# A change to a kernel

A Trainium2 kernel in raw Bass. Each change is traced through the code before it is run; then its result is given, and at the end why.

## The inputs

From the reference program:

~~~python
kernel_name = 'mk_audio_tower_d1_tok_audfeat1024_r4_31e672'
~~~

The reference program's inputs, by name, type and shape:

~~~text
x: float32 [32, 375, 80]
L0_tok_W1: float32 [640, 256]
L0_tok_b1: float32 [256]
L0_tok_W2: float32 [256, 256]
L0_tok_b2: float32 [256]
L0_tok_gamma: float32 [256]
L0_tok_beta: float32 [256]
L0_attn_kernel: float32 [3, 16, 256, 64]
L0_attn_WO: float32 [1, 1024, 256]
L0_ffn_shared_up: float32 [1, 256, 1024]
L0_ffn_shared_down: float32 [1, 1024, 256]
L0_ffn_routed_up: float32 [8, 256, 1024]
L0_ffn_routed_down: float32 [8, 1024, 256]
L0_ffn_router_w: float32 [256, 8]
~~~

## The kernel

This version passes the check below. Parts that the changes do not touch are left out, as marked.

~~~python
from contextlib import ExitStack
import concourse.bass as bass
from concourse import mybir
ALU = mybir.AluOpType
ACT = mybir.ActivationFunctionType
F32 = mybir.dt.float32
F32R = mybir.dt.float32r
I32 = mybir.dt.int32
U32 = mybir.dt.uint32
AX = mybir.AxisListType.X
P = 128
EPS = 1e-5
# ... lines 13 to 21 left out
def ge(eng, s, value):
    if not (isinstance(value, int) and value <= 0):
        eng.wait_ge(s, value)
# ... lines 25 to 47 left out
def audio_tower_kernel(nc, x, W1, b1, W2, b2, gamma, beta, qkv_w, WO, sh_up, sh_down, rt_up, rt_down, router_w, out):
# ... lines 49 to 51 left out
    SL = 1 + (L + STRIDE - (L - FRAMES) % STRIDE - FRAMES) // STRIDE
    FG = SL + 1
    TP = SL
    HD = W2.shape[1]
    MC = HD // P
    GB = 4
    NG = B // GB
    N = GB * TP
    R = 124
    C = N // R
    NC = NG * C
    PITCH = C * P
    assert C * R == N and W2.shape[1] == 2 * P
    _, H, _, DH = qkv_w.shape
    NJ = H // 2
    SCALE = 1.0 / (DH * DH * H)
    F = sh_up.shape[2]
    FC = F // P
# ... lines 70 to 75 left out
    ln_out = nc.dram_tensor("ln_out", (NG, P, 2, MC * N), F32).ap()
    slots = nc.dram_tensor("slots", (E * CAP + P, HD), F32).ap()
    y_rows = nc.dram_tensor("y_rows", ((TT + 1) * WIDE, HD), F32).ap()
    with ExitStack() as ctx:
        def sb(c, name, shape, dt=F32):
            return c.enter_context(nc.sbuf_tensor(name, shape, dt))
        def ps(c, name, shape, dt=F32):
            return c.enter_context(nc.psum_tensor(name, shape, dt))
# ... lines 84 to 87 left out
        wB = sb(ctx, "wB", [P, 2, 4096], F32R)
        ident = sb(ctx, "ident", [P, P])
        zero_c = sb(ctx, "zero_c", [P, 1])
        unit_c = sb(ctx, "unit_c", [P, 1])
        half3_c = sb(ctx, "half3_c", [P, 1])
        root_consts = lambda n: (unit_c[0:n, 0:1], half3_c[0:n, 0:1])
        bn_scale = sb(ctx, "bn_scale", [P, MC])
        bn_shift = sb(ctx, "bn_shift", [P, MC])
        p_q = sb(ctx, "p_q", [R, 2, NC])
        slot_q = sb(ctx, "slot_q", [R, 2, NC])
        tiles_i = sb(ctx, "tiles_i", [1, 4, E], I32)
        limits = sb(ctx, "limits", [R, MAXK - 1])
        turn_at = sb(ctx, "turn_at", [R, 2, MAXK - 1])
        def hidden(g, m):
            return h_s[:, bass.ds(g, 1), m, 0:N].rearrange("p o n -> p (o n)")
        def h_rows(g, lo=0, hi=C * HD):
            return h_s[0:R, bass.ds(g, 1), :, :].rearrange("p o m n -> p (o m n)")[:, lo:hi]
        def by_rows(t):
            return t.rearrange("p (c r) -> p c r", r=P)[:, :, 0:R]
        def by_chunk(t):
            return t.rearrange("p (c r) -> p c r", r=R)
        def h_chunk(g, c):
            return h_rows(g, c * HD, (c + 1) * HD)
        with ExitStack() as c:
            XW = 3 * P
            TK = FG
            PAD = TK + 2
            N1 = (GB - 1) * PAD + TK
            raw_s = sb(c, "raw_s", [P, 7, HD])
            raw_w = sb(c, "raw_w", [P, 4096])
            w1 = sb(c, "w1", [P, 2, 5, HD], F32R)
            w2 = sb(c, "w2", [P, 2, MC, HD], F32R)
            b1c = sb(c, "b1c", [P, MC])
            b2c = sb(c, "b2c", [P, MC])
# ... lines 122 to 127 stand in the diff
            stats = sb(c, "stats", [P, MC, NG, 6])
            mv = sb(c, "mv", [P, MC, 2])
            bn_t = sb(c, "bn_t", [P, 2, MC])
            tr_ps = ps(c, "tr_ps", [P, 2, 4, P])
            l1_ps = ps(c, "l1_ps", [P, MC, 512])
            l2_ps = ps(c, "l2_ps", [P, MC, 512])
            ident_zero = sem(c, "ident_zero")
            consts = sem(c, "consts")
            edge_pad = sem(c, "edge_pad")
            grp_pad = [sem(c, "grp_pad_%d" % i) for i in range(2)]
            warmed = sem(c, "act_warmed")
            w_in = [sem(c, "w_in_%d" % i) for i in range(4)]
            vec_in = sem(c, "vec_in")
            w_hi = sem(c, "w12_hi")
            w_lo = sem(c, "w12_lo")
            attn_in = [sem(c, "attn_in_%d" % i) for i in range(4)]
            attn_hi = sem(c, "attn_hi")
            attn_lo = sem(c, "attn_lo")
            x_in = [sem(c, "x_in_%d" % i) for i in range(2)]
            turned = sem(c, "turned")
            grp_hi = sem(c, "grp_hi")
            grp_lo = sem(c, "grp_lo")
            l1_done = sem(c, "l1_done")
            l1_relu = sem(c, "l1_relu")
            l1_hi = sem(c, "l1_hi")
            l1_split = sem(c, "l1_split")
            l2_done = sem(c, "l2_done")
            l2_relu = sem(c, "l2_relu")
            bn_seen = sem(c, "bn_seen")
            v_chain = sem(c, "v_chain")
            block = c.enter_context(nc.Block())
            X_LOADS = 5
            TAPS = ((0, 0), (1, 0), (2, 0), (0, 1), (1, 1))
# ... lines 161 to 232 left out
            def _(pe):
                def turn(g, b):
                    if b == 0:
                        pe.wait_ge(x_in[g % 2], (g // 2 + 1) * X_LOADS * 16)
                    if g > 0:
                        pe.wait_ge(grp_lo, g * GB + (b - 1))
                    for q in range(3):
                        to = tr_ps[:, b % 2, q, 0:FG] if g > 0 else first_bank(b)[:, q, :]
                        ins = pe.transpose(to, frames[:, g % 2, b, q * P:(q + 1) * P],
                                           ident[0:FG, 0:FG])
                    ins.then_inc(turned, 1)
                def layer1(g, m):
                    pe.wait_ge(grp_lo, (g + 1) * GB)
                    ge(pe, l1_relu, (g - 1) * MC + (m + 1))
                    k = 0
                    for tap, (q, s) in enumerate(TAPS):
                        if g == 0 and m == 0:
                            pe.wait_ge(w_lo, tap + 1)
                        for wp, dp in PASSES:
                            ins = pe.matmul(l1_ps[:, m, 0:N1], w1[:, wp, tap, m * P:(m + 1) * P],
                                            grp[g % 2][:, dp, q, :, :].rearrange("p b t -> p (b t)")[:, s:s + N1],
                                            start=(k == 0), stop=(k == 14))
                            k += 1
                    ins.then_inc(l1_done, 1)
                def layer2(g):
                    if g == 0:
                        pe.wait_ge(w_lo, 7)
                    pe.wait_ge(l1_split, (g + 1) * MC)
                    for m in range(MC):
                        ge(pe, l2_relu, (g - 1) * MC + (m + 1))
                        k = 0
                        for q in range(MC):
                            for wp, dp in PASSES:
                                ins = pe.matmul(l2_ps[:, m, 0:N], w2[:, wp, q, m * P:(m + 1) * P], t1s[:, dp, q, :],
# ... lines 267 to 278 stand in the diff
                            if q == 1:
                                ins.then_inc(l2_done, 1)
                pe.wait_ge(consts, 2)
                for _ in range(32):
                    pe.transpose(tr_ps[:, 1, 3, :], ident[:, :], ident[:, :])
                for b in range(GB):
                    turn(0, b)
                layer1(0, 0)
                turn(1, 0)
                turn(1, 1)
# ... lines 289 to 300 stand in the diff
                    layer1(g, 1)
                layer2_by_inputs(NG - 1)
                for _ in range(22):
                    pe.matmul(l1_ps[:, 0, 0:N], w2[:, HI, 0, 0:P], t1s[:, HI, 0, :], start=True, stop=True)
            @block.scalar
            def _(act):
                def turned_hi(g, b):
                    act.wait_ge(turned, g * GB + (b + 1))
                    if b == 0:
                        ge(act, l1_done, (g - 1) * MC)
                        if g < 2:
                            act.wait_ge(grp_pad[g], 1)
                    at = tr_ps[:, b % 2, 0:3, 0:FG] if g > 0 else first_bank(b)
                    act.activation(grp[g % 2][:, HI, :, b, 0:FG], at, ACT.Copy).then_inc(grp_hi, 1)
                def relu1(g, m):
                    ge(act, l1_split, (g - 1) * MC + (m + 1))
                    act.wait_ge(l1_done, g * MC + (m + 1))
                    act.activation(t1[:, m, :].rearrange("p (b t) -> p b t", b=GB),
                                   l1_ps[:, m, 0:GB * PAD].rearrange("p (b t) -> p b t", b=GB)[:, :, 0:SL], ACT.Relu,
                                   bias=b1c[:, m:m + 1]).then_inc(l1_relu, 1)
                def relu2(g, m):
                    act.wait_ge(l2_done, g * MC + (m + 1))
                    act.activation(hidden(g, m), l2_ps[:, m, 0:N], ACT.Relu, bias=b2c[:, m:m + 1]).then_inc(l2_relu, 1)
                def attn_part(k):
                    act.wait_ge(attn_in[k % 4], 16 * (1 if k < 4 else 1 + ATTN_LOADS[k]))
                    w = (wA, wB)[k // 4]
                    act.activation(w[:, HI, quarter(k)], raw_w[:, quarter(k)], ACT.Copy).then_inc(attn_hi, 1)
                act.wait_ge(edge_pad, 1)
                load_edges(act, 0)
                act.wait_ge(consts, 1)
                act.activation(b1c[:, 0:1], zero_c[:, :], ACT.Copy).then_inc(warmed, 1)
                act.wait_ge(warmed, 1)
                for v, t in ((b1, b1c), (b2, b2c), (gamma, gam), (beta, bet)):
                    act.dma_start(t[:, :].unsqueeze(2), v.rearrange("(c p o) -> p c o", p=P, o=1),
# ... lines 335 to 365 left out
            def _(dve):
# ... lines 367 to 371 left out
                def split1(g, m):
                    ge(dve, l2_done, g * MC)
# ... lines 374 to 378 left out
                def count(g, m):
                    dve.wait_ge(l2_relu, g * MC + (m + 1))
# ... lines 381 to 391 left out
                for q in range(7):
                    dve.wait_ge(w_hi, q + 1)
                    to, hi_part = ((w1[:, i, q, :] if q < 5 else w2[:, i, q - 5, :]) for i in (LO, HI))
                    dve.tensor_tensor(to, raw_s[:, q, :], hi_part, ALU.subtract).then_inc(w_lo, 1)
                chain = Chain(dve, v_chain)
                for g in range(NG):
                    if g > 0:
                        attn_part(g - 1)
                        split1(g - 1, 1)
                    if g + 1 < NG:
                        turned_lo(g + 1, 0)
                        turned_lo(g + 1, 1)
                    if g > 0:
                        count(g - 1, 0)
                        count(g - 1, 1)
                    split1(g, 0)
                    if g + 1 < NG:
                        turned_lo(g + 1, 2)
                        turned_lo(g + 1, 3)
                attn_part(NG - 1)
                split1(NG - 1, 1)
                count(NG - 1, 0)
                count(NG - 1, 1)
                dve.wait_ge(bn_seen, NG * MC)
                for m in range(MC):
                    ins = dve.bn_aggr(mv[:, m, :], stats[:, m, :, :].rearrange("p g s -> p (g s)"))
                chain.then(ins)
                dve.tensor_scalar(bn_t[:, 0, :], mv[:, :, 1], EPS, -0.5, ALU.add, ALU.mult)
                chain.then(dve.tensor_scalar(bn_t[:, 1, :], mv[:, :, 1], EPS, None, ALU.add))
                chain.then(seed(dve, bn_scale[:, :], bn_t[:, 1, :]))
                for step in range(9):
                    chain.then(fused_newton(dve, step, bn_scale[:, :], bn_t[:, 0, :], bn_t[:, 1, :]))
                dve.wait_ge(vec_in, 64)
                chain.then(dve.scalar_tensor_tensor(out=bn_scale[:, :], in0=bn_scale[:, :], scalar=ROOT_UNIT, in1=gam[:, :],
                                                    op0=ALU.mult, op1=ALU.mult))
                chain.then(dve.tensor_tensor(bn_shift[:, :], mv[:, :, 0], bn_scale[:, :], ALU.mult))
# ... lines 428 to 434 stand in the diff
        row_mv = [sb(ctx, "row_mv%d" % i, [R, C, 2]) for i in (1, 2)]
        row_h = [sb(ctx, "row_h%d" % i, [R, C]) for i in (1, 2)]
        row_t = [sb(ctx, "row_t%d" % i, [R, C]) for i in (1, 2)]
        row_r = [sb(ctx, "row_r%d" % i, [R, C]) for i in (1, 2)]
        sx = sb(ctx, "sx", [P, 2, MC, N], F32R)
        split2 = sb(ctx, "split2", [P, 2, MC, N], F32R)
        rw = sb(ctx, "rw", [P, MC, E])
        rw_s = sb(ctx, "rw_s", [P, MC, 2, E], F32R)
        small = [R, C, E]
        ex = sb(ctx, "ex", small)
        tops = sb(ctx, "tops", small)
        top_i = sb(ctx, "top_i", small, U32)
        idx = sb(ctx, "idx", [R, C, 2])
        mask = sb(ctx, "mask", [R, 2, C, E])
        both = sb(ctx, "both", [R, C + 1, E], F32R)
        rank = sb(ctx, "rank", small)
        pick = sb(ctx, "pick", [R, 2, C, E])
        slot_f = sb(ctx, "slot_f", [R, 2, C])
        slot_now = sb(ctx, "slot_now", [R, 2, C], U32)
        row_mx = sb(ctx, "row_mx", [R, C])
        row_sum = sb(ctx, "row_sum", [R, C])
        next_row = sb(ctx, "next_row", [R, E])
        numbers = sb(ctx, "numbers", [R, E])
        line_rest = sb(ctx, "line_rest", [P, 8])
        before_w = sb(ctx, "before_w", [R, R], F32R)
# ... lines 460 to 465 stand in the diff
        filled = [sem(ctx, "filled_act"), sem(ctx, "filled_dve")]
        taken = [sem(ctx, "taken_act"), sem(ctx, "taken_dve")]
        h_added = sem(ctx, "h_added")
        affine = sem(ctx, "affine")
        affine_half = sem(ctx, "affine_half")
        rows_seen = sem(ctx, "rows_seen")
        z_there = sem(ctx, "z_there")
        moments_there = sem(ctx, "moments_there")
        tables_clear = sem(ctx, "tables_clear")
        tables_set = sem(ctx, "tables_set")
        y_cleared = sem(ctx, "y_cleared")
        rows_free = sem(ctx, "rows_free")
        sums_there = sem(ctx, "sums_there")
        rows_there = sem(ctx, "rows_there")
        kept = sem(ctx, "kept")
        turned_there = sem(ctx, "turned_there")
        split_done = sem(ctx, "split_done")
        ln = [{k: sem(ctx, "ln%d_%s" % (i + 1, k)) for k in ("chain", "out", "hi")} for i in range(2)]
        stored = sem(ctx, "stored")
        logits_shifted = sem(ctx, "logits_shifted")
        logits_exp = sem(ctx, "logits_exp")
        masks_done = sem(ctx, "masks_done")
        slots_set = sem(ctx, "slots_set")
        scattered = sem(ctx, "scattered")
        cleared = sem(ctx, "cleared")
        slots_known = sem(ctx, "slots_known")
        probs_there = sem(ctx, "probs_there")
        sending = sem(ctx, "sending")
        r_chain = sem(ctx, "r_chain")
        sh_hi = sem(ctx, "sh_hi")
        sh_lo = sem(ctx, "sh_lo")
        up_done = sem(ctx, "up_done")
        warmed = sem(ctx, "warmed")
        sx_in = sem(ctx, "sx_in")
        raw_sh = ExitStack()
        raw2 = sb(raw_sh, "raw2", [P, 4096])
        raw2_in = sem(ctx, "raw2_in")
        with ExitStack() as c:
            NU = 2 * NJ
            VW = 4 * P
            SH_PARTS = 8
            xg = sb(c, "xg", [P, 2, MC, N], F32R)
            qT = sb(c, "qT", [P, 2, N])
            kT = sb(c, "kT", [P, 2, N])
            v_rows = sb(c, "v_rows", [TP, 2, GB, VW])
            prob = sb(c, "prob", [TP, 4, 4, TP])
            probT = sb(c, "probT", [TP, 4, 4 * TP])
            pair_rest = sb(c, "pair_rest", [P, 16])
            oT = sb(c, "oT", [P, 2, 2, C * P], F32R)
            zeros = sb(c, "zeros", [P, HD], F32R)
            mx = sb(c, "mx", [TP, 2, 4])
# ... lines 517 to 524 stand in the diff
            rw_in = sem(c, "rw_in")
            rw_hi = sem(c, "rw_hi")
            rw_lo = sem(c, "rw_lo")
            scores_done = sem(c, "scores_done")
            max_done = sem(c, "max_done")
            shifted = sem(c, "shifted")
            exp_done = sem(c, "exp_done")
            sum_done = sem(c, "sum_done")
            recip_done = sem(c, "recip_done")
            scaled = sem(c, "scaled")
            turned = sem(c, "p_turned")
            turned_out = sem(c, "p_turned_out")
            pv_done = sem(c, "pv_done")
            o_hi = sem(c, "o_hi")
            o_lo = sem(c, "o_lo")
            wo_done = sem(c, "wo_done")
            block = c.enter_context(nc.Block())
            def tiles(kind):
                ahead, behind = kind != "last", kind != "first"
                t = ["q1", "k1", "v00", "v01"] + ["p10"] * ahead + ["q2", "k2", "v02"] + ["p11"] * ahead + ["v03", "q3", "k3"]
                t += ["v10", "q4", "k4", "v11", "q5", "k5", "v12"] + ["z20", "z21"] * behind + ["q6", "k6"]
                t += ["logits"] * behind + ["v13", "q7", "k7"] + ["z10", "z11", "q0"] * ahead + ["rank"] * behind
                return t + ["k0"] * ahead
            def bank_of(tile):
                if tile[0] in "vz":
                    return int(tile[2]) % 2
                return 1 if tile[0] == "k" or tile == "p11" else 0
            SERIES = {"start": ["p10", "p11", "z10", "z11", "q0", "k0"], "drain": ["z20", "z21", "logits", "rank"]}
            SERIES.update({kind: tiles(kind) for kind in ("first", "middle", "last")})
            def number(g, tile, back=0):
                bank = bank_of(tile)
                series = {kind: [t for t in ts if bank_of(t) == bank] for kind, ts in SERIES.items()}
                size = {kind: len(ts) for kind, ts in series.items()}
                before = size["start"] + size["first"]
# ... lines 559 to 571 left out
            def begin(pe, g, tile):
                ge(pe, taken[bank_of(tile)], number(g, tile) - 1)
# ... lines 574 to 616 left out
            def hi(act, g, i, m, n):
# ... lines 618 to 626 left out
                act.activation(to[:, HI, m, :], pj_ps[:, m, 0:N], ACT.Copy).then_inc(ln[i]["hi"], 1)
# ... lines 628 to 631 left out
            def moments(dve, g, i, n):
                ge(dve, ln[i]["chain"], n * LN_STEPS)
# ... lines 634 to 642 left out
            def spread(dve, i, n):
                dve.wait_ge(ln[i]["chain"], n * LN_STEPS + 1)
                ge(dve, ln[i]["out"], n)
# ... lines 646 to 677 left out
            def lo(dve, g, i, m, n):
                dve.wait_ge(ln[i]["hi"], n * MC + (m + 1, 2 - m)[i])
                to, z = (xg, split2)[i], pj_ps[:, m, 0:N]
# ... lines 681 to 692 left out
            def route(dve, n, step, at=None):
# ... lines 694 to 736 left out
                elif step == "slots":
                    dve.tensor_reduce(slot_f[:, :, :], pick[:, :, :, :], AX, ALU.add).then_inc(slots_known, 1)
                    ge(dve, scattered, n * (2 * C * 16))
# ... lines 740 to 770 left out
            def shared_up(pe, to, f):
                k = 0
                for m in range(MC):
                    for wp, dp in PASSES:
                        at = m * F + f * P
                        ins = pe.matmul(to, wS[:, wp, at:at + P], sx[:, dp, m, :], start=(k == 0), stop=(k == 5))
                        k += 1
                ins.then_inc(up_done, 1)
# ... lines 779 to 787 left out
            def _(sp):
# ... lines 789 to 792 left out
                sp.dma_start(raw2[:, 2048:4096].rearrange("p (c n) -> p c n", c=FC),
# ... lines 794 to 809 left out
            def _(pe):
                def v_tile(g, tile):
# ... lines 812 to 814 left out
                    for m in range(MC):
                        for dp, wp in PASSES:
                            at = m * 1024 + jj * VW
                            ins = pe.matmul(pj_ps[0:TP, b % 2, 0:VW], xg[:, dp, m, b * TP:(b + 1) * TP],
# ... lines 819 to 821 left out
                def qk_tile(g, tile):
# ... lines 823 to 825 left out
                    for m in range(MC):
                        if tile == "q0" and m == 1:
                            pe.wait_ge(taken[1], number(g, "z11"))
                        for wp, dp in PASSES:
                            at = m * 2048 + t * 1024 + j * P
                            ins = pe.matmul(pj_ps[:, t, 0:N], wA[:, wp, at:at + P], xg[:, dp, m, :],
# ... lines 832 to 834 left out
                def scores(g, j):
                    for t in range(2):
                        pe.wait_ge(taken[t], number(g, "qk"[t] + str(j), back=0 if j else 1))
                    ge(pe, shifted, g * NU + 2 * j)
                    for b in range(GB):
                        cols = slice(b * TP, (b + 1) * TP)
# ... lines 841 to 845 left out
                def turn(g, u):
                    ge(pe, turned_out, g * NU + u)
                    pe.wait_ge(scaled, g * NU + (u + 1))
                    for i in range(4):
                        ins = pe.transpose(t_ps[:, i * TP:(i + 1) * TP], prob[:, u % 4, i, :], ident[0:TP, 0:TP])
                    ins.then_inc(turned, 1)
                def values(g, j):
# ... lines 853 to 855 left out
                    pe.wait_ge(turned_out, g * NU + 2 * (j + 1))
                    ge(pe, o_lo, g * NJ + j)
                    for b in range(GB):
                        cols = slice(b * TP, (b + 1) * TP)
                        for h in range(2):
                            at = (j % 4) * P + h * DH
                            ins = pe.matmul(o_ps[h * DH:(h + 1) * DH, cols], v_rows[:, j // 4, b, at:at + DH],
                                            probT[:, (2 * j + h) % 4, cols], start=True, stop=True)
                    ins.then_inc(pv_done, 1)
                def output(g, j, cs=range(C)):
                    pe.wait_ge(o_lo, g * NJ + (j + 1))
                    if j == 0:
                        ge(pe, h_added, g)
# ... lines 869 to 877 left out
                def group(g, behind, ahead):
                    V = {0: "v00", 1: "v01", 2: "v02", 3: "v03", 5: "v10", 7: "v11", 8: "v12", 11: "v13"}
                    for p in range(NJ):
# ... lines 881 to 890 left out
                        elif behind:
                            turn(g - 1, NU + 2 * p - 3)
# ... lines 893 to 914 left out
                        elif behind:
                            turn(g - 1, NU - 2)
# ... lines 917 to 929 left out
                        pe.matmul(y_ps[:, 0, :], wB[:, HI, 0:P], wA[:, HI, 0:512], start=True, stop=True)
                def start():
                    rows_tile(pe, -1, 0, 0)
                    rows_tile(pe, -1, 1, 0)
                    spin(15)
                    for c in range(C):
                        pe.wait_ge(z_there, c + 1)
                        for m in range(MC):
                            if c == 0:
                                begin(pe, -1, "z1%d" % m)
                            ins = pe.transpose(pj_ps[:, m, c * R:(c + 1) * R], z_rows[:, c, m * P:(m + 1) * P], ident[0:R, 0:R])
                            if c == C - 1:
                                ins.then_inc(filled[m], 1)
                    pe.wait_ge(rw_lo, 1)
                    pe.wait_ge(ring_zero, 1)
                    pe.wait_ge(tri_set, 2)
                    spin(3)
                    qk_tile(-1, "q0")
                    qk_tile(-1, "k0")
                def drain():
                    g = NG - 1
                    turn(g, NU - 3)
                    pe.wait_ge(sx_in, 16)
                    pe.wait_ge(sh_lo, SH_PARTS)
                    pe.wait_ge(shifted, NG * NU - 1)
                    shared_up(pe, sc_ps[:, 0, 0:N], 0)
                    output(g, NJ - 3)
                    turn(g, NU - 2)
                    values(g, NJ - 2)
                    turn(g, NU - 1)
                    pe.wait_ge(shifted, NG * NU)
                    shared_up(pe, sc_ps[:, 1, 0:N], 1)
                    output(g, NJ - 2)
# ... lines 963 to 968 stand in the diff
                def take(g, tile):
                    act.wait_ge(filled[0], number(g, tile))
                def take_q(g, j, n):
                    take(g, "q%d" % j)
                    ge(act, scores_done, n * NJ + (j - 1))
                    act.activation(qT[:, j % 2, :], pj_ps[:, 0, 0:N], ACT.Copy).then_inc(taken[0], 1)
                def take_k(g, j, n):
                    act.wait_ge(filled[1], number(g, "k%d" % j))
                    ge(act, scores_done, n * NJ + (j - 1))
                    act.activation(kT[:, j % 2, :], pj_ps[:, 1, 0:N], ACT.Copy).then_inc(taken[1], 1)
                def take_v(g, tile):
                    jj, b = int(tile[1]), int(tile[2])
                    take(g, tile)
                    ge(act, pv_done, g * NJ + 4 * (jj - 1))
                    act.activation(v_rows[:, jj, b, :], pj_ps[0:TP, 0, 0:VW], ACT.Copy).then_inc(taken[0], 1)
                def normalise_batch(n):
                    if not (isinstance(n, int) and n == 0):
                        act.wait_ge(filled[1], number(n - 1, "p11", back=1))
                    for m in range(MC):
                        ins = act.activation(hs[:, m, :], hidden(n, m), ACT.Identity,
                                             bias=bn_shift[:, m:m + 1], scale=bn_scale[:, m:m + 1])
                    ins.then_inc(affine, 1)
                def exps(g, u):
                    act.wait_ge(shifted, g * NU + (u + 1))
                    act.activation(prob[:, u % 4, :, 0:SL], prob[:, u % 4, :, 0:SL], ACT.Exp, scale=SCALE
                                   ).then_inc(exp_done, 1)
                def take_turned(g, u):
                    act.wait_ge(turned, g * NU + (u + 1))
                    ge(act, pv_done, g * NJ + (u // 2 - 1))
                    act.activation(probT[:, u % 4, :], t_ps[:, 0:4 * TP], ACT.Copy).then_inc(turned_out, 1)
                def take_o(g, j):
                    act.wait_ge(pv_done, g * NJ + (j + 1))
                    ge(act, wo_done, g * NJ + (j - 1))
                    act.activation(by_rows(oT[:, j % 2, HI, :]), by_chunk(o_ps[:, 0:N]), ACT.Copy).then_inc(o_hi, 1)
                def group(g, behind, ahead):
                    V = {0: "00", 2: "02", 5: "10", 8: "12"}
                    for p in range(NJ):
# ... lines 1006 to 1013 left out
                        elif behind:
                            take_turned(g - 1, NU + 2 * p - 3)
# ... lines 1016 to 1032 left out
                        elif p == 0 and behind:
                            take_turned(g - 1, NU - 2)
# ... lines 1035 to 1057 left out
                def drain():
                    g = NG - 1
                    take_turned(g, NU - 3)
                    take_turned(g, NU - 2)
                    take_o(g, NJ - 2)
                    take_turned(g, NU - 1)
# ... lines 1064 to 1067 left out
            def _(dve):
                def take(g, tile):
                    dve.wait_ge(filled[1], number(g, tile))
                def take_v(g, tile):
                    jj, b = int(tile[1]), int(tile[2])
                    take(g, tile)
                    ge(dve, pv_done, g * NJ + 4 * (jj - 1))
                    dve.tensor_copy(v_rows[:, jj, b, :], pj_ps[0:TP, 1, 0:VW]).then_inc(taken[1], 1)
# ... lines 1076 to 1081 left out
                def shift(g, u):
                    dve.wait_ge(scores_done, g * NJ + (u // 2 + 1))
                    s4 = s_ps[:, u % 2, 0:4 * TP].rearrange("p (i t) -> p i t", i=4)[:, :, 0:SL]
                    dve.tensor_reduce(mx[:, u % 2, :], s4, AX, ALU.max).then_inc(max_done, 1)
                    ge(dve, turned, g * NU + (u - 3))
                    dve.wait_ge(max_done, g * NU + (u + 1))
                    dve.tensor_tensor(prob[:, u % 4, :, 0:SL], s4, mx[:, u % 2, :].unsqueeze(2).broadcast_to([TP, 4, SL]),
                                      ALU.subtract).then_inc(shifted, 1)
                def total(g, u):
                    dve.wait_ge(exp_done, g * NU + (u + 1))
                    ge(dve, scaled, g * NU + (u - 1))
                    dve.tensor_reduce(sm[:, u % 2, :], prob[:, u % 4, :, 0:SL], AX, ALU.add).then_inc(sum_done, 1)
                    dve.wait_ge(sum_done, g * NU + (u + 1))
                    dve.reciprocal(rc[:, u % 2, :], sm[:, u % 2, :]).then_inc(recip_done, 1)
                def take_o(g, j):
                    dve.wait_ge(o_hi, g * NJ + (j + 1))
                    dve.tensor_tensor(by_rows(oT[:, j % 2, LO, :]), by_chunk(o_ps[:, 0:N]), by_rows(oT[:, j % 2, HI, :]),
# ... lines 1099 to 1188 left out
            def _(pool):
                THIRDS = (range(1, 6), range(6, 10), range(10, ROOT_STEPS))
                def shared_part(q, low):
                    cols = slice(q * 512, (q + 1) * 512)
                    if not low:
                        pool.wait_ge(raw2_in, 32)
                        pool.tensor_tensor(wS[:, HI, cols], raw2[:, cols], zero_c[:, 0:1].broadcast_to([P, 512]), ALU.add
                                           ).then_inc(sh_hi, 1)
                    else:
                        pool.wait_ge(sh_hi, q + 1)
                        pool.tensor_tensor(wS[:, LO, cols], raw2[:, cols], wS[:, HI, cols], ALU.subtract).then_inc(sh_lo, 1)
                def group(g, behind, ahead, scattering=True):
                    for u in range(NU):
                        pool.wait_ge(recip_done, g * NU + (u + 1))
                        p = prob[:, u % 4, :, 0:SL]
                        pool.tensor_tensor(p, p, rc[:, u % 2, :].unsqueeze(2).broadcast_to([TP, 4, SL]), ALU.mult
# ... lines 1205 to 1228 left out
                    pool.tensor_tensor(rw_s[:, :, LO, :], rw[:, :, :], rw_s[:, :, HI, :], ALU.subtract).then_inc(rw_lo, 1)
                    for k in range(1, MAXK):
                        pool.memset(limits[:, k - 1:k], float(k * P))
                    a, b = turn_at[:, 0, :], turn_at[:, 1, :]
                    pool.memset(turn_at[:, :, 0:6], 0.0)
                    pool.memset(a[:, 6:], 1.0)
                    pool.memset(b[:, 6:], -1.0).then_inc(tables_clear, 1)
                    pool.wait_ge(tables_clear, 1)
                    pool.memset(a[:, 7::3], -1.0)
                    pool.memset(b[:, 7::3], 2.0)
                    pool.memset(b[:, 4:5], 1.0)
                    pool.memset(b[:, 5:6], 0.0).then_inc(tables_set, 1)
                start()
                group(0, False, True, False)
                group(1, True, True, False)
                with pool.Fori(2, NG - 1) as g:
                    group(g, True, True)
                group(NG - 1, True, False)
        raw_sh.close()
        with ExitStack() as c:
            G1 = 3
            YR = 8
            raw = sb(c, "raw", [P, 4096])
            half_pair = sb(c, "half_pair", [P, 16])
            rows_in = sb(c, "rows_in", [P, 3, HD])
            rx = sb(c, "rx", [P, 2, MC, WIDE], F32R)
            act_s = sb(c, "act_s", [P, 2, FC, WIDE], F32R)
            rows_out = sb(c, "rows_out", [P, 3, HD])
            found = sb(c, "found", [R, E])
            over = sb(c, "over", [R, 3, E, MAXK - 1])
            tiles_f = sb(c, "tiles_f", [R, 4, E])
            edges = sb(c, "edges", [R, 3, E])
            jumps = sb(c, "jumps", [R, 3, E])
# ... lines 1262 to 1268 stand in the diff
            v_chain = sem(c, "t_chain")
            gelu_done = sem(c, "gelu_done")
            act_hi = sem(c, "act_hi")
            act_lo = sem(c, "act_lo")
            dn_done = sem(c, "dn_done")
            summed = sem(c, "summed")
            w0_in = sem(c, "w0_in")
            w0_hi = sem(c, "w0_hi")
            w0_lo = sem(c, "w0_lo")
            w_in = sem(c, "w_in")
            w_hi = sem(c, "w_hi")
            w_split = sem(c, "w_split")
            rows_loaded = sem(c, "rows_loaded")
            xt_done = sem(c, "rxt_done")
            x_hi = sem(c, "rx_hi")
            x_lo = sem(c, "rx_lo")
            rup_done = sem(c, "rup_done")
            ract_hi = sem(c, "ract_hi")
            rgelu_done = sem(c, "rgelu_done")
            ract_lo = sem(c, "ract_lo")
            rdn_done = sem(c, "rdn_done")
            y_out = sem(c, "y_out")
            y_stored = sem(c, "y_stored")
            rows_ready = sem(c, "rows_ready")
            m_chain = sem(c, "m_chain")
            act_rest = sem(c, "act_rest")
            dn_clear = sem(c, "dn_clear")
            y_at_set = sem(c, "y_at_set")
            gathered = [sem(c, "gathered_%d" % b) for b in range(YR)]
            last_first = sem(c, "last_first")
            first = sem(c, "first")
            combined = sem(c, "combined")
            out_done = sem(c, "out_done")
# ... lines 1302 to 1304 left out
            def up_bank(f, width):
                return (sc_ps if f % 4 < 2 else up2_ps)[:, f % 2, 0:width]
# ... lines 1307 to 1329 left out
            def _(pool):
# ... lines 1331 to 1338 left out
                def fetch(n, par, up, down):
                    w = weights[par]
                    pool.dma_start(raw[:, 0:2048].rearrange("p (c n) -> p c n", c=MC), up).then_inc(w_in, 16)
                    pool.dma_start(raw[:, 2048:4096].rearrange("p (c n) -> p c n", c=FC), down).then_inc(w_in, 16)
# ... lines 1343 to 1377 left out
            def _(sp):
                SPLIT = ((0, 112), (112, R))
                out_rows = out.rearrange("b s n -> (b s) n")
                def store_out(g, chunks=range(C)):
                    sp.wait_ge(combined, g * C + chunks[-1] + 1)
                    sp.wait_ge(summed, g * C + chunks[-1] + 1)
                    to = out_rows[g * N:(g + 1) * N, :].rearrange("(c p) n -> p c n", p=R)[:, chunks[0]:chunks[-1] + 1, :]
# ... lines 1385 to 1389 left out
                sp.dma_start(raw[:, 2048:4096].rearrange("p (c n) -> p c n", c=FC),
                             rt_down[0].rearrange("(c p) n -> p c n", p=P)).then_inc(w0_in, 16)
                sp.wait_ge(up_done, FC)
                load_split(sp, 1)
                store_split(sp, LN)
                for g in range(2, G1):
                    sp.wait_ge(up_done, g * FC)
# ... lines 1397 to 1418 left out
            def _(pe):
                def up(w, g, fs=range(FC)):
                    if fs[0] == 0:
                        pe.wait_ge(sx_in, (g + 1) * 16)
                    for f in fs:
                        if f >= 4 or not (isinstance(g, int) and g == 0):
                            pe.wait_ge(act_lo, g * FC + (f - 3))
                        k = 0
                        for m in range(MC):
                            for wp, dp in PASSES:
                                at = m * F + f * P
                                ins = pe.matmul(up_bank(f, N), w[:, wp, at:at + P], sx[:, dp, m, :],
                                                start=(k == 0), stop=(k == 5))
                                k += 1
                        ins.then_inc(up_done, 1)
                def down(w, g, cs=range(C)):
                    for c in cs:
                        down_part(w, g, c, range(FC))
                def down_part(w, g, c, fs):
                    if fs[0] == 0:
# ... lines 1439 to 1442 left out
                        else:
                            ge(pe, summed, (g - 1) * C + (3, 2)[c])
                    for f in fs:
                        if c == 0:
                            pe.wait_ge(act_lo, g * FC + (f + 1))
                        for k, (dp, wp) in enumerate(PASSES):
                            at = 2048 + f * HD
                            ins = pe.matmul(dn_chunk(c), act_s[:, dp, f, c * P:(c + 1) * P], w[:, wp, at:at + HD],
                                            start=(f == 0 and k == 0), stop=(f == FC - 1 and k == 2))
                    if fs[-1] == FC - 1:
                        ins.then_inc(dn_done, 1)
                def turn_rows(n0):
                    pe.wait_ge(rows_loaded, n0 * 16 + 16)
                    for m in range(MC):
                        for a in range(3):
                            ins = pe.transpose(tr_ps[:, m, a * P:(a + 1) * P], rows_in[:, a, m * P:(m + 1) * P], ident[:, :])
                    ins.then_inc(xt_done, 1)
                def tile(w, e, n0, width):
                    pe.wait_ge(w_split, e + 1)
                    pe.wait_ge(x_lo, n0 + 1)
                    for f in range(FC):
                        pe.wait_ge(ract_lo, 1 + n0 * FC + max(f - 3, 0))
                        k = 0
                        for m in range(MC):
                            for wp, dp in PASSES:
                                at = m * F + f * P
                                ins = pe.matmul(up_bank(f, width), w[:, wp, at:at + P], rx[:, dp, m, 0:width],
                                                start=(k == 0), stop=(k == 5))
                                k += 1
                        ins.then_inc(rup_done, 1)
                    turn_rows(n0 + 1)
                    pe.wait_ge(y_out, 1 + n0)
                    pe.wait_ge(summed, G1 * C)
                    for a in range(width // P):
                        k = 0
                        for f in range(FC):
                            if a == 0:
                                pe.wait_ge(ract_lo, 1 + n0 * FC + (f + 1))
                            for dp, wp in PASSES:
                                at = 2048 + f * HD
                                ins = pe.matmul(dn_ps[:, a // 2, a % 2 * HD:(a % 2 + 1) * HD], act_s[:, dp, f, a * P:(a + 1) * P],
# ... lines 1484 to 1490 stand in the diff
                down_part(wS, 0, 0, range(4, FC))
                down_part(wS, 0, 1, range(0, 4))
                logits_tile(pe, LG, LN)
                down_part(wS, 0, 1, range(4, FC))
                down(wS, 0, range(2, C))
                rank_tile(pe, LG, LN)
                up(wS, 1)
                down(wS, 1)
                up(wS, 2)
                down(wS, 2, range(0, 2))
                pe.wait_ge(taken[0], number(LG, "rank"))
                pe.wait_ge(taken[1], number(LG, "z21"))
                turn_rows(0)
                down(wS, 2, range(2, C))
                pe.wait_ge(x_lo, 1)
                pe.wait_ge(tiles_set, 1)
                with pe.Fori(0, E // 2) as i:
                    for par in range(2):
                        e = i * 2 + par
                        wide, narrow, t0 = tiles_in_one(pe, e)
                        with pe.Fori(0, wide) as t:
                            tile(weights[par], e, t0 + t, WIDE)
                        with pe.Fori(0, narrow) as t:
                            tile(weights[par], e, t0 + wide + t, NARROW)
                wide, narrow, t0 = tiles_of(pe, E - 1)
                pe.wait_ge(x_lo, t0 + wide + narrow + 1)
                up(wS, G1)
                pe.wait_ge(y_out, 1 + t0 + wide + narrow)
                down(wS, G1)
                with pe.Fori(G1 + 1, NG) as g:
                    up(wS, g)
                    down(wS, g)
            @block.scalar
            def _(act):
                def gelus(g, fs=range(FC)):
                    for f in fs:
                        act.wait_ge(up_done, g * FC + (f + 1))
                        if f == 0 and not (isinstance(g, int) and g == 0):
                            act.wait_ge(dn_done, g * C)
                        act.activation(by_rows(act_s[:, HI, f, :]), by_chunk(up_bank(f, N)), ACT.Gelu).then_inc(act_hi, 1)
                        act.wait_ge(act_hi, g * FC + (f + 1))
                        act.activation(up_bank(f, N), up_bank(f, N), ACT.Gelu).then_inc(gelu_done, 1)
# ... lines 1533 to 1549 left out
                gelus(2, range(4, FC))
# ... lines 1551 to 1559 left out
                def tile(n0, width):
                    for f in range(FC):
                        act.wait_ge(rup_done, n0 * FC + (f + 1))
# ... lines 1563 to 1565 left out
                        act.wait_ge(ract_hi, n0 * FC + (f + 1))
# ... lines 1567 to 1585 left out
            def _(dve):
                def split(g, f):
                    dve.wait_ge(gelu_done, g * FC + (f + 1))
                    dve.tensor_tensor(by_rows(act_s[:, LO, f, :]), by_chunk(up_bank(f, N)), by_rows(act_s[:, HI, f, :]),
# ... lines 1590 to 1614 left out
                def splits(g, fs=range(FC)):
# ... lines 1616 to 1670 left out
                splits(0, range(4, FC))
# ... lines 1672 to 1694 left out
                splits(2, range(4, FC))
# ... lines 1696 to 1705 left out
                def tile(n0, width):
                    for f in range(FC):
                        dve.wait_ge(rgelu_done, 1 + n0 * FC + (f + 1))
# ... lines 1709 to 1732 left out
                for g in range(G1, NG):
                    for f in range(FC):
# ... lines 1735 to 1746 left out
def kernel(**inputs):
# ... lines 1748 to 1752 left out
    for name in _INS:
        a = np.ascontiguousarray(inputs[name])
        arrays[f"in_{name}"] = a
        args.append(nc.dram_tensor(f"in_{name}", a.shape, mybir.dt.from_np(a.dtype), kind="ExternalInput").ap())
    shape = (inputs["x"].shape[0], 93, inputs["L0_tok_W2"].shape[1])
    args.append(nc.dram_tensor("out_0", shape, F32, kind="ExternalOutput").ap())
# ... lines 1759 to 1761 left out
~~~

## The check

Each version is built for the chip and then run in the instruction-level simulator with its race detector on. The run must end, and the outputs must be finite and agree with the reference within bounds. A version can fail by a data race, a semaphore race, a deadlock, NaN or inf, wrong values, a read of memory that it has not written, or a refusal by the build. The simulator fills memory that was never written with NaN and refuses most reads of bytes that still belong to an earlier tile.

## Change 1, to the kernel above

~~~diff
--- before.py
+++ after.py
@@ -122,6 +122,7 @@
             gam = sb(c, "gam", [P, MC])
             bet = sb(c, "bet", [P, MC])
             frames = sb(c, "frames", [FG, 2, GB, XW])
+            grp_line = sb(c, "grp_line", [P, 16])
             grp = [sb(c, "grp%d" % i, [P, 2, 3, GB, PAD], F32R) for i in range(2)]
             t1 = sb(c, "t1", [P, MC, N])
             t1s = sb(c, "t1s", [P, 2, MC, N], F32R)
@@ -267,12 +268,14 @@
                                                 start=(k == 0), stop=(k == 5))
                                 k += 1
                         ins.then_inc(l2_done, 1)
-                def layer2_by_inputs(g):
-                    for q in range(MC):
+                def layer2_by_inputs(g, qs=range(MC)):
+                    if g == 0 and qs[0] == 0:
+                        pe.wait_ge(w_lo, 7)
+                    for q in qs:
                         pe.wait_ge(l1_split, g * MC + (q + 1))
                         for m in range(MC):
                             if q == 0:
-                                pe.wait_ge(l2_relu, (g - 1) * MC + (m + 1))
+                                ge(pe, l2_relu, (g - 1) * MC + (m + 1))
                             for k, (wp, dp) in enumerate(PASSES):
                                 ins = pe.matmul(l2_ps[:, m, 0:N], w2[:, wp, q, m * P:(m + 1) * P], t1s[:, dp, q, :],
                                                 start=(q == 0 and k == 0), stop=(q == 1 and k == 2))
@@ -289,12 +292,16 @@
                 layer1(0, 1)
                 turn(1, 2)
                 turn(1, 3)
+                layer2_by_inputs(0, range(0, 1))
                 for g in range(1, NG):
                     layer1(g, 0)
                     if g + 1 < NG:
                         turn(g + 1, 0)
                         turn(g + 1, 1)
-                    layer2(g - 1)
+                    if g == 1:
+                        layer2_by_inputs(0, range(1, MC))
+                    else:
+                        layer2(g - 1)
                     if g + 1 < NG:
                         turn(g + 1, 2)
                         turn(g + 1, 3)
@@ -428,7 +435,9 @@
                 chain.then(dve.tensor_tensor(bn_shift[:, :], bet[:, :], bn_shift[:, :], ALU.subtract))
         hs = sb(ctx, "hs", [P, MC, N])
         warm = sb(ctx, "warm", [P, 1])
+        half_line = [sb(ctx, "half_line%d" % i, [P, 32]) for i in range(1)]
         wS = sb(ctx, "wS", [P, 2, 4096], F32R)
+        half_line.append(sb(ctx, "half_line1", [P, 32]))
         z_rows = sb(ctx, "z_rows", [R, C, HD])
         x_rows = sb(ctx, "x_rows", [R, C, HD])
         row_st = [sb(ctx, "row_st%d" % i, [R, C, 6]) for i in (1, 2)]
@@ -460,6 +469,7 @@
         ones_w = sb(ctx, "ones_w", [R, R], F32R)
         pj_ps = ps(ctx, "pj_ps", [P, 2, 512])
         sc_ps = ps(ctx, "sc_ps", [P, 2, 512])
+        up2_ps = ps(ctx, "up2_ps", [P, 2, 512])
         ones_set = sem(ctx, "ones_set")
         tri_set = sem(ctx, "tri_set")
         numbers_set = sem(ctx, "numbers_set")
@@ -517,8 +527,7 @@
             sm = sb(c, "sm", [TP, 2, 4])
             rc = sb(c, "rc", [TP, 2, 4])
             s_ps = sc_ps[0:TP, :, :]
-            t_ps = ps(c, "t_ps", [TP, 512])
-            o_ps = ps(c, "o_ps", [P, 512])
+            t_ps, o_ps = up2_ps[0:TP, 0, :], up2_ps[:, 1, :]
             y_ps = ps(c, "y_ps", [P, MC, 512])
             ring_zero = sem(c, "ring_zero")
             oT_rest = sem(c, "oT_rest")
@@ -963,6 +972,8 @@
                     values(g, NJ - 1)
                     rank_tile(pe, g, g - 1)
                     output(g, NJ - 1)
+                    pe.wait_ge(turned_out, NG * NU)
+                    shared_up(pe, up2_ps[:, 0, 0:N], 2)
                 run(pe, start, group, drain)
             @block.scalar
             def _(act):
@@ -1262,7 +1273,6 @@
             beyond = sb(c, "beyond", [R, 2 * NC, 3 * E])
             moved = sb(c, "moved", [R, 2 * NC])
             y_at = sb(c, "y_at", [R, 2, NC], U32)
-            up2_ps = ps(c, "up2_ps", [P, 2, 512])
             dn_ps = ps(c, "dn_ps", [P, MC, 512])
             tr_ps = pj_ps
             tiles_set = sem(c, "tiles_set")
@@ -1484,7 +1494,7 @@
                                                 w[:, wp, at:at + HD], start=(k == 0), stop=(k == 3 * FC - 1))
                                 k += 1
                     ins.then_inc(rdn_done, 1)
-                up(wS, 0, range(2, FC))
+                up(wS, 0, range(3, FC))
                 down_part(wS, 0, 0, range(0, 4))
                 back_tile(pe, LG, 1, 1, LN, z_rows)
                 back_tile(pe, LG, 1, 0, LN, z_rows)
~~~

### Trace

1. Hunks in order.
 - `grp_line` [P,16]: 64 bytes per partition in the first block, ahead of `grp`. No engine names it.
 - `layer2_by_inputs(g, qs)`: the `w_lo` wait moves in for g 0, and the `l2_relu` wait becomes `ge`. Touches `l2_ps`, `t1s`, `w2`, `l1_split`, `l2_done`.
 - PE order: input half q=0 of layer 2 for group 0 runs before `layer1(1, 0)`; half q=1 replaces `layer2(0)`.
 - `half_line` twice: 128 bytes on each side of `wS`, in the outer scope.
 - `up2_ps` (two banks) moves from the third block to the outer scope. `t_ps` becomes its bank 0 on TP partitions, `o_ps` its bank 1.
 - The PE drain adds a `turned_out` wait and `shared_up(..., 2)` into bank 0.
 - The third block drops its own `up2_ps` and starts `up` at f=3.

2. Shapes. The output has 93 rows, so TP=93, N=4·93=372 and C=3. `wS` has 4096 columns; `down` starts at 2048 and `at = m * F + f * P`, so with MC=2, F=1024 and FC=8.

3. Can `layer2_by_inputs(0, range(0, 1))` wait for something behind it on PE? It waits for `w_lo` 7 and `l1_split` 1. DVE makes all seven `w_lo` increments in the loop printed before its group loop. In trip g=0 DVE then runs `turned_lo(1,0)`, `turned_lo(1,1)`, `split1(0,0)`, `turned_lo(1,2)`, `turned_lo(1,3)`. In the old order `layer1(1,0)` waited `grp_lo` 8, which comes only after `turned_lo(1,3)`, hence after `split1(0,0)` on the same queue. The new wait therefore asks for less than the following instruction already asked for, and every PE instruction it could depend on (`layer1(0,0)`, turns of group 1) stands ahead of it. No cycle arises.

4. Remaining waits of the first trip. With g=0, m=0 and 1, `(g - 1) * MC + (m + 1)` gives -1 and 0, and `ge` emits nothing for a value at or below zero. That is right, as no earlier group has filled `l2_ps`. For the last call with NG-1, both values are positive and the waits stand as before.

5. Accumulation across the interruption. The q=0 half issues k=0 with start and k=1, 2 without, for m=0 and m=1. Each m is a 512-column fp32 bank. Then `layer1(1,0)` writes `l1_ps[:,0]`, and `turn(2,0)`, `turn(2,1)` write `tr_ps`. Could one of these clear the partial sums' written bits? The Trainium skill's PSUM page says a starting matmul clears its own 2 KiB bank in the quadrants it writes. The intervening writes go to other tensors with whole banks, since `l1_ps` and `tr_ps` are also bank-sized per index. `first_bank(b)` is used only for g=0; its definition is left out, but its turns precede `layer1(0,0)`, which waits for `grp_lo` 4. The q=1 half then adds three matmuls, stop at k=2. Six products per m, as in `layer2`.

6. Is `t1s` stable between the halves? q=0 reads column block 0 after `l1_split` 1. `split1(0,1)` runs next on DVE at the head of trip g=1 and its name and the `q + 1` count tie it to block 1; its body is partly left out. The next writer of block 0 is `split1(1,0)`, with `ge(dve, l2_done, g * MC)`, that is 2. For group 0 `l2_done` rises only under `if q == 1`, so it reaches 2 after the q=0 half has read the block. `relu2(0,0)` waits for 1 and `relu2(0,1)` for 2, the same counts as before.

7. Does the q=1 half deadlock? It waits for `l1_split` 2, by `split1(0,1)`; the removed `layer2(0)` waited for `(g + 1) * MC`, also 2, at the same spot. Its `w_lo` 7 wait is now met earlier on the same queue. From g=2, `layer2(g-1)` is untouched.

8. PSUM space. Second block: `pj_ps` 2, `sc_ps` 2, `up2_ps` 2, `y_ps` 2, total 8 banks. Third block: the first six plus `dn_ps` 2, total 8. First block: `tr_ps`, `l1_ps`, `l2_ps` make 6, and the outer tensors come after that block closes. It fits exactly, with no hidden fourth pair in the printed lines.

9. Views. `up2_ps[0:TP, 0, :]` is a two-dimensional view; `t_ps[:, i * TP:(i + 1) * TP]` ends at column 372, and `o_ps[h * DH:..., cols]` keeps its partition offsets. `s_ps = sc_ps[0:TP, :, :]` is sliced again in the same manner, and `l1_ps[:, m, ...]` is rearranged from such a view. All operands stay on PE, ACT and DVE, which may touch PSUM.

10. The drain's new matmuls overwrite bank 0, where `t_ps` lived. Who reads it last? Only `take_turned` on ACT, in the printed lines, and it increments `turned_out` on the copy itself. NU increments per group over NG groups end at NG·NU; the ACT drain has `take_turned(g, NU - 1)`. `pe.wait_ge(turned_out, NG * NU)` therefore holds PE until that last read completes. Is the count reachable there? `turn(g, NU - 1)` is earlier in the PE drain, and `values(g, NJ-1)` already needs g·NU + 2·NJ = NG·NU. Satisfied.

11. A bank clash with DVE or ACT reading `o_ps` at that time? Those reads are bank 1; the new writes are bank 0. The PSUM page forbids the same bank and quadrant only.

12. Operands of `shared_up(..., 2)`: `wS` columns m·1024+256 to +384, both halves, after `sh_lo` 8 (all eight 512-column parts); `sx` after `sx_in` 16. Both waits stand earlier in the drain. The next `load_split(sp, 1)` follows `up_done` FC, so `sx` still holds group 0.

13. Counting `up_done`: f=0, 1, 2 in the drain give 3, `up(wS, 0, range(3, 8))` gives 5, total 8. `gelus` waits for f+1, so f=2 is ready at 3. `up_bank(2, N)` has f%4=2, hence `up2_ps[:, 0]`, the bank written in the drain, now one tensor across both blocks. f=3 goes to bank 1 with no wait, as f<4; its last use as `o_ps` lies in the previous block. Does anything within the drain order it? `output(g, NJ - 1)` waits for `o_lo` NG·NJ, which DVE raises after its final read of `o_ps`, and ACT's HI read precedes that. So order holds without relying on the block's end. f=6 reuses bank 0 after `act_lo` 3, past f=2.

14. SBUF space grows by 256 bytes in the later blocks and 64 in the first. E and lines 84 to 87 are left out, so the total cannot be formed; the second block is large, and this remains an open risk. Starts stay aligned for four-byte data, and no pad is read.

15. Weighing: the riskiest new access is the drain's write into bank 0 of `up2_ps`, closed by `pe.wait_ge(turned_out, NG * NU)`. The split accumulation is closed by separate banks and `l2_done` on q=1 only. No fault was found in the printed lines; the forecast is a pass, with space as the main doubt.

Verdict before the run: it passes the check (chance of passing: 87 in 100).

### Result

The version passed the check. It also gave the right result on a Trainium2 chip.

## Why change 1 passed

A near version read memory that it had not written, or went out of bounds:

~~~text
RuntimeError: Attempt to read data for psum tensor up2_ps (id: 9) accessed memory that's potentially conflicting with
  - t_ps (line 83, 
~~~

From that version to this one:

~~~diff
--- before.py
+++ after.py
@@ -470,4 +470,5 @@
         pj_ps = ps(ctx, "pj_ps", [P, 2, 512])
         sc_ps = ps(ctx, "sc_ps", [P, 2, 512])
+        up2_ps = ps(ctx, "up2_ps", [P, 2, 512])
         ones_set = sem(ctx, "ones_set")
         tri_set = sem(ctx, "tri_set")
@@ -527,7 +528,5 @@
             rc = sb(c, "rc", [TP, 2, 4])
             s_ps = sc_ps[0:TP, :, :]
-            t_bank = ps(c, "t_ps", [P, 512])
-            t_ps = t_bank[0:TP, :]
-            o_ps = ps(c, "o_ps", [P, 512])
+            t_ps, o_ps = up2_ps[0:TP, 0, :], up2_ps[:, 1, :]
             y_ps = ps(c, "y_ps", [P, MC, 512])
             ring_zero = sem(c, "ring_zero")
@@ -975,5 +974,5 @@
                     output(g, NJ - 1)
                     pe.wait_ge(turned_out, NG * NU)
-                    shared_up(pe, t_bank[:, 0:N], 2)
+                    shared_up(pe, up2_ps[:, 0, 0:N], 2)
                 run(pe, start, group, drain)
             @block.scalar
@@ -1275,5 +1274,4 @@
             moved = sb(c, "moved", [R, 2 * NC])
             y_at = sb(c, "y_at", [R, 2, NC], U32)
-            up2_ps = ps(c, "up2_ps", [P, 2, 512])
             dn_ps = ps(c, "dn_ps", [P, MC, 512])
             tr_ps = pj_ps
~~~

The riskiest place is the product that the drain computes early: `shared_up(pe, up2_ps[:, 0, 0:N], 2)` writes PSUM in the second block, and Gelu reads it in the third through `up_bank(2, N)`. It holds because `up2_ps` is now allocated once in the outer scope, and `t_ps, o_ps = up2_ps[0:TP, 0, :], up2_ps[:, 1, :]` are only views of it. Writer and reader thus name the same tensor. Within bank 0, `pe.wait_ge(turned_out, NG * NU)` holds the overwrite until the last `take_turned` copy has completed.

The near version wrote the product into `t_bank`, a tensor named "t_ps" belonging to the second block, while the third block allocated its own `up2_ps`. Its message says that a read of psum tensor up2_ps met memory potentially conflicting with t_ps. The read is likely the Gelu of f=2, since `up(wS, 0, range(3, FC))` leaves f=2 unwritten under the new name. The deciding rule, that the simulator refuses most reads of data through a tensor other than the one that wrote it, comes from the message and the check's text.

No run of the near version on a chip is shown.

The trace in hindsight. Steps 10 and 13 decided it: the overwrite waits for `turned_out`, and the bank is "now one tensor across both blocks". The near version had that wait too, and lacked the shared tensor.

Step 2's "F=1024 and FC=8" is right, and the printed lines fix it more firmly than the step shows: the assert gives HD=256, and the 2048 columns of `raw2[:, 2048:4096]`, cut into FC pieces of HD columns, give FC=8. Step 6 leans on the left-out body of `split1`, and step 13 on the left-out increment of `o_lo`; both said so only in part or not at all. 

The result settles the space doubt of step 14.

To carry over. When a result is computed early in one block and read in the next, check that both use one tensor allocated in a scope spanning both, and that the last reader of the aliased bank is waited for.
